# A change to a kernel

A Trainium2 kernel in raw Bass. Each change is traced through the code before it is run; then its result is given, and at the end why.

## The inputs

From the reference program:

~~~python
kernel_name = 'mk_seq_postln_d1_jaxref_r8_7db3f8'
_drawn_inputs = setup_inputs
def setup_inputs(seed: int=0):
    np.random.seed(seed)
    _w = jnp.asarray
    def _L0_attn_setup():
        import jax, jax.numpy as jnp
        import numpy as np
        N_HEADS = 16
        key = jax.random.key(seed)
        ks = jax.random.split(key, 8)
        B, T, D = (2, 256, 128)
        hd, rank = (D // N_HEADS, 32)
        std = 0.02
        inp = {'x': jax.random.normal(ks[0], (B, T, D), jnp.float32), 'Wq': jax.random.normal(ks[1], (D, D), jnp.float32) * std, 'bq': jnp.zeros((D,), jnp.float32), 'Wk': jax.random.normal(ks[2], (D, D), jnp.float32) * std, 'bk': jnp.zeros((D,), jnp.float32), 'Wv': jax.random.normal(ks[3], (D, D), jnp.float32) * std, 'bv': jnp.zeros((D,), jnp.float32), 'Wo': jax.random.normal(ks[4], (D, D), jnp.float32) * std, 'bo': jnp.zeros((D,), jnp.float32), 'U': jnp.linalg.qr(jax.random.normal(ks[5], (hd, rank), jnp.float32))[0], 'V': jnp.linalg.qr(jax.random.normal(ks[6], (hd, rank), jnp.float32))[0]}
        return inp
    _L0_attn_in = _L0_attn_setup()
    def _L0_ffn_setup():
        import jax, jax.numpy as jnp
        import numpy as np
        D_MODEL = 128
        NUM_EXPERTS = 8
        HIDDEN = 512
        TOP_K = 2
        key = jax.random.key(seed)
        ks = jax.random.split(key, 6)
        x = jax.random.normal(ks[0], (2, 128, D_MODEL), dtype=jnp.float32)
        gate_w = jax.random.normal(ks[1], (NUM_EXPERTS, D_MODEL), dtype=jnp.float32) * (1.0 / np.sqrt(D_MODEL))
        w1 = jax.random.normal(ks[2], (NUM_EXPERTS, HIDDEN, D_MODEL), dtype=jnp.float32) * (1.0 / np.sqrt(D_MODEL))
        b1 = jax.random.normal(ks[3], (NUM_EXPERTS, HIDDEN), dtype=jnp.float32) * 0.01
        w2 = jax.random.normal(ks[4], (NUM_EXPERTS, D_MODEL, HIDDEN), dtype=jnp.float32) * (1.0 / np.sqrt(HIDDEN))
        b2 = jax.random.normal(ks[5], (NUM_EXPERTS, D_MODEL), dtype=jnp.float32) * 0.01
        return {'x': x, 'gate_w': gate_w, 'w1': w1, 'b1': b1, 'w2': w2, 'b2': b2}
    _L0_ffn_in = _L0_ffn_setup()
    _d = {'L0_attn_x': _L0_attn_in['x'], 'L0_attn_Wq': _L0_attn_in['Wq'], 'L0_attn_bq': _L0_attn_in['bq'], 'L0_attn_Wk': _L0_attn_in['Wk'], 'L0_attn_bk': _L0_attn_in['bk'], 'L0_attn_Wv': _L0_attn_in['Wv'], 'L0_attn_bv': _L0_attn_in['bv'], 'L0_attn_Wo': _L0_attn_in['Wo'], 'L0_attn_bo': _L0_attn_in['bo'], 'L0_attn_U': _L0_attn_in['U'], 'L0_attn_V': _L0_attn_in['V'], 'L0_ffn_gate_w': _L0_ffn_in['gate_w'], 'L0_ffn_w1': _L0_ffn_in['w1'], 'L0_ffn_b1': _L0_ffn_in['b1'], 'L0_ffn_w2': _L0_ffn_in['w2'], 'L0_ffn_b2': _L0_ffn_in['b2']}
    _x0 = _d['L0_attn_x']
    _d['L0_attn_x'] = jax.random.normal(jax.random.fold_in(jax.random.key(seed), 1), (16, 512, 128), dtype=_x0.dtype)
    del _x0
    return _d
def setup_inputs(seed=0):
    import zlib
    import numpy as np
    out = dict(_drawn_inputs(seed))
    spreads = {'L0_attn_bq': (0.0, 0.8),
     'L0_attn_bk': (0.0, 0.8),
     'L0_attn_bv': (0.0, 0.1),
     'L0_attn_bo': (0.0, 0.1)}
    factors = {'L0_attn_Wq': 8.0,
     'L0_attn_Wk': 8.0,
     'L0_attn_Wv': 3.771,
     'L0_ffn_b1': 8.0,
     'L0_ffn_b2': 8.0}
    for name, (base, spread) in spreads.items():
        noise = np.random.default_rng([zlib.crc32(name.encode()), seed]).standard_normal(out[name].shape)
        drawn = base * np.exp(spread * noise) if base else spread * noise
        out[name] = jnp.asarray(drawn.astype(out[name].dtype))
    for name, factor in factors.items():
        out[name] = (out[name] * factor).astype(out[name].dtype)
    return out
~~~

## The kernel

This version passes the check below. Parts that the changes do not touch are left out, as marked.

~~~python
import concourse.bass as bass
from concourse import mybir
from contextlib import ExitStack
B, T, D = 16, 512, 128
H, R = 16, 8
E, HID = 8, 512
P = 128
QT = T // P
HB = HID // P
EPS = 1e-5
HG = 4
PAIRS = H // 2
# ... lines 13 to 21 left out
TILES = 2 * B * T // P + E
ROW = D + 2
TOP_STEPS = 19
V_COLS = R + 1
# ... lines 26 to 29 left out
SCALE_AT = 18
class Batch:
    def __init__(self, i, c):
        self.i, self.c = i, c
        self.parity = c % 2
    def __add__(self, d):
        return Batch(self.i, self.c + d)
    def count(self, per_batch, events):
        return self.i * (2 * per_batch) + (self.c * per_batch + events)
    def count_parity(self, per_batch, events):
        return self.i * per_batch + ((self.c // 2) * per_batch + events)
    def row(self):
        return self.i * (2 * T) + self.c * T
def is_first(b):
    return isinstance(b.i, int) and b.c == -2
def wait(engine, sem, value):
    if isinstance(value, int) and value <= 0:
        return
    engine.wait_ge(sem, value)
def build_layer(nc, x, wq, bq, wk, bk, wv, bv, wo, bo, u, v, gate_w, w1, b1, w2, b2, out):
# ... lines 50 to 53 left out
    out_rows = out.rearrange("b t d -> (b t) d")
# ... lines 55 to 57 left out
    y_d = nc.dram_tensor("y_d", (2 * B * T, D), fp32, kind="Internal").ap()
    i32 = mybir.dt.int32
    top = ExitStack()
    def sem(name):
        return top.enter_context(nc.semaphore(name))
    with top:
        def sb(name, shape, dt=fp32):
            return top.enter_context(nc.sbuf_tensor(name, shape, dt))
        ident = sb("ident", [P, P])
# ... lines 67 to 87 left out
        with att:
            def asb(name, shape, dt=fp32):
                return att.enter_context(nc.sbuf_tensor(name, shape, dt))
# ... lines 91 to 106 left out
            k_ones = asb("k_ones", [P, T], bf16)
# ... lines 108 to 110 left out
            y_sb = [asb(f"y_sb{n}", [P, T]) for n in range(2)]
            inv_sum = asb("inv_sum", [P, HG, QT, HG])
            y_norm = asb("y_norm", [P, QT, H, R])
            y_t = asb("y_t", [P, T])
            res = asb("res", [P, QT, D])
            stats = asb("stats", [P, QT, 6])
# ... lines 117 to 122 stand in the diff
            prefer = asb("prefer", [P, QT, E])
            before = asb("before", [P, P], bf16)
# ... lines 125 to 170 left out
            score_ps = [att.enter_context(nc.psum_tensor(f"score_ps{n}", [P, 2, T], fp32)) for n in range(3)]
            av_ps = att.enter_context(nc.psum_tensor("av_ps", [P, T], fp32))
            misc_ps = att.enter_context(nc.psum_tensor("misc_ps", [P, T], fp32))
# ... lines 174 to 182 left out
            with nc.Block() as block:
                @block.sync
                def _(sp):
                    for n, w in enumerate((wq, wk, wv, wo)):
                        sp.dma_start(w_nat[:, n, :], w).then_inc(w_loaded, 16)
                    for n, w in enumerate((v, u)):
                        sp.dma_start(vu[:, n, :], w).then_inc(vu_loaded, 16)
                    for n, w in enumerate((bq, bk, bv)):
                        sp.dma_start(bcols[:, n:n + 1], w.rearrange("(p a) -> p a", a=1)).then_inc(b_loaded, 16)
                    sp.dma_start(bo_b[:, :], bo.rearrange("(a n) -> a n", a=1).to_broadcast([P, D])).then_inc(bo_loaded, 16)
                    sp.dma_start(gate_n[:, :], gate_w).then_inc(gate_loaded, 16)
                    sp.dma_start(b1_n[:, :], b1.rearrange("e (h p) -> (e h) p", p=P)).then_inc(b1_loaded, 16)
                    for n in range(2):
                        sp.dma_start(x_in[n][:, :, :], x_rows[n * T:(n + 1) * T, :].rearrange("(t p) d -> p t d", p=P)).then_inc(x_loaded[n], 16)
                    sp.wait_ge(bo_loaded, 16)
                    sp.wait_ge(blanks_ready, 4)
                    for n in range(2):
                        for stack_d, row, tile in ((q_stack_d[n], MAX_POS, blank), (q_stack_d[n], POS - 1, blank),
                                                   (k_stack_d[n], MAX_POS, k_ones), (k_stack_d[n], POS - 1, blank)):
                            for a in range(2):
                                sp.dma_start(stack_d[a, row, :, :, :].rearrange("r c t -> (r c) t"),
                                             tile[a * ROWS:(a + 1) * ROWS, :]).then_inc(blanks_stored, 16)
                    sp.wait_ge(blanks_stored, 16 * 16)
                    sp.wait_ge(pads_ready, 2)
                    sp.dma_start(routed_d[E * CAP:E * CAP + P, :], pad_rows[:, :]).then_inc(pads_stored, 16)
                    sp.wait_ge(pads_stored, 16)
                @block.gpsimd
                def _(pool):
# ... lines 211 to 249 left out
                def _(pe):
                    pe.wait_ge(const_ready, 3)
                    pe.wait_ge(vu_loaded, 32)
                    for n in range(2):
                        last = nc.tensor.matmul(misc_ps[:, n * R:(n + 1) * R], rep[:, :, :].rearrange("p h d -> p (h d)"),
# ... lines 255 to 276 left out
                def _(dve):
                    dve.wait_ge(pe_setup, 1)
                    nc.vector.tensor_copy(vu_rep[:, :, :].rearrange("p a r -> p (a r)"), misc_ps[:, 0:2 * R]).then_inc(dve_setup, 1)
                    dve.wait_ge(dve_setup, 1)
                    dve.wait_ge(const_ready, 3)
                    mask_c = head_mask[:, :].rearrange("p (c a) -> p a c", a=2)
                    mask_r = head_mask[:, :].unsqueeze(2).to_broadcast([P, H, R])
                    for a in range(2):
                        nc.vector.tensor_tensor(v_rh[:, a, :, :], vu_rep[:, 0, :].unsqueeze(2).to_broadcast([P, R, PAIRS]),
                                                mask_c[:, a, :].unsqueeze(1).to_broadcast([P, R, PAIRS]), ALU.mult).then_inc(dve_setup, 1)
                    nc.vector.tensor_tensor(v_hr[:, :, :], vu_rep[:, 0, :].unsqueeze(1).to_broadcast([P, H, R]), mask_r, ALU.mult).then_inc(dve_setup, 1)
                    nc.vector.tensor_tensor(u_hr[:, :, :], vu_rep[:, 1, :].unsqueeze(1).to_broadcast([P, H, R]), mask_r, ALU.mult).then_inc(dve_setup, 1)
                    dve.wait_ge(b_loaded, 48)
                    nc.vector.tensor_copy(bv_wide[:, :], bcols[:, 2:3].to_broadcast([P, P])).then_inc(dve_setup, 1)
                    dve.wait_ge(pe_setup, 2)
                    nc.vector.tensor_copy(wo_nt[:, :], score_ps[0][:, 0, 0:P]).then_inc(dve_setup, 1)
                    nc.vector.tensor_copy(gate_t[:, :], score_ps[0][:, 1, 0:E]).then_inc(dve_setup, 1)
                    nc.vector.tensor_copy(experts[:, :, B1], score_ps[0][:, 1, E:E + E * HB].rearrange("p (e h) -> p e h", h=HB)).then_inc(dve_setup, 1)
                    dve.wait_ge(place_ready, 2)
                    nc.vector.tensor_copy(tile_no[:, :], tile_no_i[:, :]).then_inc(dve_setup, 1)
                    nc.vector.memset(one_row[:, :], 1.0).then_inc(dve_setup, 1)
                    nc.vector.tensor_copy(place_f[:, :, :], place_i[:, :, :]).then_inc(dve_setup, 1)
                    nc.vector.memset(av_ps[:, :], 0.0).then_inc(dve_setup, 1)
                @block.scalar
                def _(act):
                    act.wait_ge(pe_setup, 3)
                    for n, w in enumerate((wq_t, wk_t, wv_t)):
                        nc.scalar.activation(w[:, :], score_ps[1][:, 0, n * P:(n + 1) * P], ACT.Copy)
                    act.wait_ge(pe_setup, 4)
                    nc.scalar.activation(bq_c[:, :], score_ps[2][:, 0, 0:1], ACT.Copy, scale=SCALE)
                    nc.scalar.activation(bk_c[:, :], score_ps[2][:, 0, 1:2], ACT.Copy)
                    nc.scalar.activation(bv_b[:, :], score_ps[2][:, 0, P:2 * P], ACT.Copy)
                    act.wait_ge(pe_setup, 5)
                    nc.scalar.activation(wo_t[:, :], score_ps[2][:, 1, 0:P], ACT.Copy)
            names = ("xt_done q_done k_done v_done maxt_done yt_done ynt_done wo_done st_done sm_done av_done "
# ... lines 312 to 318 stand in the diff
            stack_loaded = [sem(f"stack_loaded{n}") for n in range(HG)]
            scattered = [sem(f"scattered{n}") for n in range(2)]
            maxrow_loaded = [sem(f"maxrow_loaded{n}") for n in range(2)]
            LOADS = 2 * 16
            MAX_LOADS = 2 * 3 * 16
            def split(engine, queue, full, parts, rest_t, zeros, part_ready, value, last_sem):
                engine.tensor_tensor(parts[:, 0, :], full, zeros, ALU.add).then_inc(part_ready, 1)
                queue.wait_ge(part_ready, value(1))
                engine.tensor_tensor(rest_t, full, parts[:, 0, :], ALU.subtract).then_inc(part_ready, 1)
                queue.wait_ge(part_ready, value(2))
                engine.tensor_tensor(parts[:, 1, :], rest_t, zeros, ALU.add).then_inc(part_ready, 1)
                queue.wait_ge(part_ready, value(3))
                engine.tensor_tensor(parts[:, 2, :], rest_t, parts[:, 1, :], ALU.subtract).then_inc(last_sem, 1)
            def split_q(engine, queue, n):
                queue.wait_ge(S["q_sb"], n.count(1, 1))
                wait(queue, S["parts_stored"], n.count(16 * STORES, 0))
                wait(queue, S["split_done"], n.count(2, 0))
                split(engine, queue, q_f[:, :], q_parts, rest[:, :], zeros[:, :], S["qpart_ready"], lambda k: n.count(3, k), S["split_done"])
            def split_k(engine, queue, n):
                queue.wait_ge(S["k_sb"], n.count(1, 1))
                queue.wait_ge(S["split_done"], n.count(2, 1))
                split(engine, queue, k_f[:, :], k_parts, rest[:, :], zeros[:, :], S["kpart_ready"], lambda k: n.count(3, k), S["split_done"])
# ... lines 341 to 352 stand in the diff
                def _(pe):
                    def body(b, cur, nxt, proj, prev, prev2):
                        n1, n2, p1, p2 = b + 1, b + 2, b + -1, b + -2
                        def misc(s):
                            if s == 1 and cur:
                                wait(pe, S["red_done"], b.count(STEPS, STEPS))
                                if prev:
# ... lines 360 to 369 left out
                            if s == 5 and proj:
                                pe.wait_ge(x_loaded[n2.parity], n2.count_parity(16, 16))
# ... lines 372 to 377 left out
                                for t in range(QT):
                                    last = nc.tensor.transpose(misc_ps[:, t * P:(t + 1) * P], x_in[n2.parity][:, t, :], ident[:, :])
                                last.then_inc(S["xt_done"], 1)
                            if s == 7 and prev:
# ... lines 382 to 384 left out
                                for t in range(QT):
                                    last = nc.tensor.transpose(misc_ps[:, t * P:(t + 1) * P], y_norm[:, t, :, :].rearrange("p h r -> p (h r)"), ident[:, :])
# ... lines 387 to 392 left out
                            if s == 11 and prev:
# ... lines 394 to 396 left out
                                for t in range(QT):
                                    last = nc.tensor.matmul(misc_ps[:, t * P:(t + 1) * P], y_t[:, t * P:(t + 1) * P], wo_t[:, :], start=True, stop=True)
# ... lines 399 to 410 left out
                            if s == 17 and prev2:
# ... lines 412 to 420 left out
                                for t in range(QT + 1):
                                    for k in range(t):
                                        last = nc.tensor.matmul(misc_ps[:, t * E:(t + 1) * E], ones[:, :], chosen_any[p2.parity][:, k, :],
# ... lines 424 to 428 left out
                            if s == 19 and nxt:
# ... lines 430 to 434 left out
                                for t in range(QT):
                                    last = nc.tensor.matmul(misc_ps[:, t * P:(t + 1) * P], x_t[n1.parity][:, t * P:(t + 1) * P], wv_t[:, :], start=True, stop=True)
# ... lines 437 to 450 left out
                            if s == 25 and prev:
# ... lines 452 to 458 left out
                                for t in range(QT):
                                    last = nc.tensor.transpose(misc_ps[:, t * P:(t + 1) * P], rows[p1.parity][0][:, t, 0:D], ident[:, :])
                                last.then_inc(S["x1t_done"], 1)
                            if s == 27 and prev:
                                pe.wait_ge(S["x1t_sb"], p1.count(1, 1))
                                for t in range(QT):
                                    last = nc.tensor.matmul(misc_ps[:, t * E:(t + 1) * E], x1_t[:, t * P:(t + 1) * P], gate_t[:, :], start=True, stop=True)
# ... lines 466 to 474 left out
                        def y_transpose(n, hg):
                            pe.wait_ge(S["y_ready"], n.count(HG, hg + 1))
                            for t in range(QT):
                                last = nc.tensor.transpose(misc_ps[:, t * P:(t + 1) * P], y_sb[hg % 2][:, t * P:(t + 1) * P], ident[:, :])
                            last.then_inc(S["yt_done"], 1)
                        def av(n, j):
# ... lines 481 to 486 left out
                            for g in range(HG):
                                last = nc.tensor.matmul(av_ps[32 * g:32 * g + V_COLS, :], v_one[n.parity][:, kb, HG * hg + g, :],
# ... lines 489 to 491 left out
                        def scores(s):
# ... lines 493 to 506 left out
                            for a in range(2):
                                at = slice(a * ROWS, (a + 1) * ROWS)
                                last = nc.tensor.matmul(score_ps[2 * s % 3][:, a, :], k_stack[b.parity][at, c, kb * P:(kb + 1) * P],
                                                        q_stack[b.parity][at, c, :], start=True, stop=True, tile_position=(a * ROWS, 0))
                            last.then_inc(S["st_done"], 1)
                        def maxima(s):
# ... lines 513 to 521 left out
                            for a in range(2):
                                at = slice(a * ROWS, (a + 1) * ROWS)
                                last = nc.tensor.matmul(score_ps[(2 * s + 1) % 3 if cur else s % 2][:, a, :], q_stack[n1.parity][at, c, g * P:(g + 1) * P],
                                                        k_stack[n1.parity][at, c, :], start=True, stop=True, tile_position=(a * ROWS, 0))
                            last.then_inc(S["sm_done"], 1)
# ... lines 527 to 529 left out
                        def transpose_expert(e):
# ... lines 531 to 533 left out
                            for h in range(HB):
                                nc.tensor.transpose(score_ps[2][:, 0, h * P:(h + 1) * P], w1_n[:, e * HB + h, :], ident[:, :])
                                last = nc.tensor.transpose(score_ps[2][:, 1, h * P:(h + 1) * P], w2_n[:, e, h * P:(h + 1) * P], ident[:, :])
                            last.then_inc(experts_ps, 1)
# ... lines 538 to 549 left out
                    schedule(pe, body)
                @block.scalar
                def _(act):
                    def body(b, cur, nxt, proj, prev, prev2):
                        n1, n2, p1, p2 = b + 1, b + 2, b + -1, b + -2
                        def y_out(n, hg):
# ... lines 556 to 561 stand in the diff
                            nc.scalar.activation(experts[:, e, W2], score_ps[2][:, 1, :], ACT.Copy).then_inc(experts_copied, 1)
                        for s in range(STEPS):
                            if nxt and not cur and s in EXPERT_AT:
                                copy_expert(EXPERT_AT.index(s))
                            if s == 1 and prev:
                                y_out(p1, 3)
                            if s == 6 and proj:
                                act.wait_ge(S["xt_done"], n2.count(1, 1))
                                wait(act, S["v_done"], b.count(1, 1))
                                nc.scalar.activation(x_t[n2.parity][:, :], misc_ps[:, :], ACT.Copy).then_inc(S["xt_sb"], 1)
                            if s == 8 and prev:
# ... lines 573 to 575 left out
                            if s == 10 and proj:
                                act.wait_ge(S["q_done"], n2.count(1, 1))
                                wait(act, S["split_done"], n1.count(2, 1))
                                nc.scalar.activation(q_f[:, :], misc_ps[:, :], ACT.Identity, bias=bq_c[:, :], scale=SCALE).then_inc(S["q_sb"], 1)
                            if s == 16 and proj:
# ... lines 581 to 586 stand in the diff
                                nc.scalar.activation(x1_t[:, :], misc_ps[:, :], ACT.Copy).then_inc(S["x1t_sb"], 1)
                            if s == 30 and prev:
                                act.wait_ge(S["logits_sb"], p1.count(1, 1))
                                nc.scalar.activation(exps[:, :, :], logits[:, :, :], ACT.Exp).then_inc(S["exps_sb"], 1)
                            if s == 31 and prev:
                                act.wait_ge(S["x1_ready"], p1.count(QT, QT))
                                nc.scalar.activation(rows[p1.parity][1][:, :, 0:D], rows[p1.parity][0][:, :, 0:D], ACT.Copy).then_inc(S["copied"], 1)
# ... lines 594 to 602 left out
                def _(dve):
                    def body(b, cur, nxt, proj, prev, prev2):
                        n1, n2, p1, p2 = b + 1, b + 2, b + -1, b + -2
                        def neg(n, half):
                            dve.wait_ge(S["maxt_done"], n.count(2, half + 1))
                            wait(dve, S["maxsplit_done"], n.count(2, half - 1))
                            nc.vector.tensor_scalar(neg_max[half][:, :], misc_ps[0:HALF, 0:P], -1.0, None, ALU.mult).then_inc(S["negmax_sb"], 1)
                        def y_normalise(n, hg):
                            dve.wait_ge(S["yt_done"], n.count(HG, hg + 1))
                            ps = misc_ps[:, :].rearrange("p (t g c) -> p t g c", t=QT, g=HG)
                            nc.vector.reciprocal(inv_sum[:, hg, :, :], ps[:, :, :, R]).then_inc(S["yn_inv"], 1)
                            dve.wait_ge(S["yn_inv"], n.count(HG, hg + 1))
                            wait(dve, S["ynt_done"], n.count(1, 0))
                            nc.vector.tensor_tensor(y_norm[:, :, HG * hg:HG * hg + HG, :], ps[:, :, :, 0:R],
                                                    inv_sum[:, hg, :, :].unsqueeze(3).to_broadcast([P, QT, HG, R]), ALU.mult).then_inc(S["yn_sb"], 1)
# ... lines 618 to 623 stand in the diff
                            for t in range(QT):
                                nc.vector.bn_stats(stats[:, t, :], res[:, t, :]).then_inc(S["stats_ready"], 1)
# ... lines 626 to 637 stand in the diff
                            ch, rw = chosen[n.parity], rows[n.parity]
                            if k == 0:
# ... lines 640 to 644 left out
                            elif k == 1:
                                step = nc.vector.tensor_tensor(logits[:, :, :], lg, wide(top_logit), ALU.subtract)
# ... lines 647 to 708 left out
                        for s in range(STEPS):
# ... lines 710 to 719 left out
                            if s == 4 and prev:
                                y_normalise(p1, 3)
                            if s == 12 and prev:
# ... lines 723 to 725 left out
                            if s == 20 and nxt:
                                dve.wait_ge(S["v_done"], n1.count(1, 1))
                                wait(dve, S["av_done"], b.count(STEPS // 2, 0))
# ... lines 729 to 736 stand in the diff
                                neg(n1, 0)
                            if s == 28 and prev:
# ... lines 739 to 742 left out
                            if s == 31 and prev:
# ... lines 744 to 778 left out
                def _(pool):
                    def body(b, cur, nxt, proj, prev, prev2):
# ... lines 781 to 798 left out
                            nc.gpsimd.tensor_tensor(var_eps[:, :], mean_var[:, :, 1], eps_t[:, :], ALU.add).then_inc(S["vareps_ready"], 1)
                            pool.wait_ge(S["vareps_ready"], p1.count(1, 1))
                            wait(pool, S["x1_ready"], p1.count(QT, 0))
                            nc.gpsimd.tensor_tensor(rstd[:, :], var_eps[:, :], neg_half[:, :], ALU.pow).then_inc(S["rstd_ready"], 1)
# ... lines 803 to 818 left out
                def _(sp):
                    def body(b, cur, nxt, proj, prev, prev2):
# ... lines 821 to 841 left out
                        if proj and not is_first(b) and not is_first(p1):
                            wait(sp, S["xt_done"], b.count(1, 1))
                            sp.dma_start(x_in[n2.parity][:, :, :], tokens(x_rows, n2)).then_inc(x_loaded[n2.parity], 16)
# ... lines 845 to 847 left out
                        if cur:
                            wait(sp, S["xbo_ready"], p1.count(1, 0))
                            sp.dma_start(x_res[b.parity][:, :, :], tokens(x_rows, b)).then_inc(xres_loaded[b.parity], 16)
                            max_rows(b, 1)
                        if proj:
                            sp.wait_ge(S["split_done"], n2.count(2, 1))
                            store_parts(q_stack_d[n2.parity], q_parts, Q_PLACES)
                            sp.wait_ge(S["split_done"], n2.count(2, 2))
# ... lines 856 to 864 left out
                        if is_first(b):
                            sp.dma_start(w1_n, w1.rearrange("e (h p) d -> p (e h) d", p=P)).then_inc(experts_loaded, 16)
                            sp.dma_start(w2_n, w2.rearrange("e d h -> d e h")).then_inc(experts_loaded, 16)
                            sp.dma_start(experts[:, :, B2], b2.rearrange("(a e) d -> a e d", a=1).to_broadcast([P, E, D])).then_inc(b2_loaded, 16)
                    schedule(sp, body)
                    sp.wait_ge(b2_loaded, 16)
                    sp.wait_ge(table_step, 1)
                    for e in range(E):
                        end = sp.value_load(next_row_i[0:1, e:e + 1], min_val=e * CAP, max_val=e * CAP + B * T)
                        sp.dma_start(routed_d[bass.ds(end, P), :], pad_rows[:, :]).then_inc(pads_stored, 16)
# ... lines 875 to 886 stand in the diff
            hidden = [msb(f"hidden{n}", [P, HB, P]) for n in range(4)]
            hidden_r = [msb(f"hidden_r{n}", [P, HB, P]) for n in range(4)]
            y_bias = [msb(f"y_bias{n}", [P, D]) for n in range(2)]
            weight = [msb(f"weight{n}", [P, 1]) for n in range(RING)]
            place = [msb(f"place{n}", [P, 1], i32) for n in range(RING)]
            half_x = [msb(f"half_x{n}", [P, D]) for n in range(4)]
            y_out = [msb(f"y_out{n}", [P, D]) for n in range(RING)]
            up_ps = [moe.enter_context(nc.psum_tensor(f"up_ps{n}", [P, HID], fp32)) for n in range(4)]
            down_ps = [moe.enter_context(nc.psum_tensor(f"down_ps{n}", [P, D], fp32)) for n in range(2)]
            xt_ps = [moe.enter_context(nc.psum_tensor(f"xt_ps{n}", [P, P], fp32)) for n in range(2)]
            names = "xt_done xt_out w_copied up_done biased relu_out down_done y_bias_done half_done y_done"
# ... lines 898 to 903 stand in the diff
                with engine.Fori(1, TILES // RING - 1) as i:
                    for u in range(RING):
                        step(i, u)
                for u in range(RING):
                    step(TILES // RING - 1, u)
            def before_last(i, u):
                return (i, u - 2) if u >= 2 else (i - 1, u + RING - 2)
            with nc.Block() as block:
                @block.sync
                def _(sp):
                    def load(i, u):
                        row = sp.value_load(tile_row[0:1, bass.ds(i * RING + u, 1)], min_val=0, max_val=E * CAP)
                        wait(sp, M["half_done"], i * RING + (u - 7))
                        sp.dma_start(x_rows_sb[u][:, :], routed_d[bass.ds(row, P), :]).then_inc(rows_loaded[u], 16)
# ... lines 918 to 923 stand in the diff
                        pe.wait_ge(rows_loaded[u], i * 16 + 16)
                        nc.tensor.transpose(xt_ps[u % 2][:, :], x_rows_sb[u][:, 0:D], ident[:, :]).then_inc(M["xt_done"], 1)
                    def up(i, u):
# ... lines 927 to 929 left out
                        for h in range(HB):
                            last = nc.tensor.matmul(up_ps[u % 4][:, h * P:(h + 1) * P], w_cur[u][:, h * P:(h + 1) * P], xt_sb[u % 2][:, :],
                                                    start=True, stop=True)
                        last.then_inc(M["up_done"], 1)
                    def down(i, u):
                        pe.wait_ge(M["relu_out"], i * RING + (u + 1))
                        for h in range(HB):
                            last = nc.tensor.matmul(down_ps[u % 2][:, :], hidden_r[u % 4][:, h, :],
                                                    w_cur[u][:, HID + h * D:HID + (h + 1) * D],
                                                    start=(h == 0), stop=(h == HB - 1))
                        last.then_inc(M["down_done"], 1)
                    def step(i, u):
# ... lines 942 to 944 left out
                        has_next = not (isinstance(i, int) and i == TILES // RING - 1 and u == RING - 1)
# ... lines 946 to 950 left out
                    x_transpose(0, 0)
                    loop_tiles(pe, step)
# ... lines 953 to 958 stand in the diff
                        e = act.value_load(tile_expert[0:1, bass.ds(i * RING + u, 1)], min_val=0, max_val=E - 1)
                        wait(act, M["y_bias_done"], i * RING + (u - 7))
                        nc.scalar.activation(w_cur[u][:, :], experts[:, bass.ds(e, 1), :].rearrange("p a h -> p (a h)"),
                                             ACT.Copy).then_inc(M["w_copied"], 1)
                    def step(i, u):
                        if not (isinstance(i, int) and i == TILES // RING - 1 and u + W_AHEAD >= RING):
                            copy_w(*((i, u + W_AHEAD) if u + W_AHEAD < RING else (i + 1, u + W_AHEAD - RING)))
                        act.wait_ge(M["biased"], i * RING + (u + 1))
                        nc.scalar.activation(hidden_r[u % 4][:, :, :], hidden[u % 4][:, :, :], ACT.Relu).then_inc(M["relu_out"], 1)
# ... lines 968 to 973 stand in the diff
                        dve.wait_ge(M["xt_done"], i * RING + (u + 1))
                        wait(dve, y_scattered[u], i * 16)
                        nc.vector.tensor_copy(weight[u][:, :], x_rows_sb[u][:, D:D + 1])
                        nc.vector.tensor_copy(place[u][:, :], x_rows_sb[u][:, D + 1:ROW].bitcast(i32))
                        nc.vector.tensor_copy(xt_sb[u % 2][:, :], xt_ps[u % 2][:, :]).then_inc(M["xt_out"], 1)
                    def y(i, u):
# ... lines 980 to 985 left out
                        nc.vector.scalar_tensor_tensor(y_out[u][:, :], y_bias[u % 2][:, :], weight[u][:, :], half_x[u % 4][:, :],
                                                       ALU.mult, ALU.add).then_inc(M["y_done"], 1)
                    def step(i, u):
# ... lines 989 to 995 left out
                        nc.vector.tensor_tensor(hidden[u % 4][:, :, :], up_ps[u % 4][:, :].rearrange("p (h t) -> p h t", t=P),
# ... lines 997 to 1000 left out
                    x_out(0, 0)
# ... lines 1002 to 1007 stand in the diff
                        pool.wait_ge(M["xt_out"], i * RING + (u + 1))
                        wait(pool, M["y_done"], done)
                        nc.gpsimd.tensor_tensor(half_x[u % 4][:, :], x_rows_sb[u][:, 0:D], halves[:, :].to_broadcast([P, D]),
                                                ALU.mult).then_inc(M["half_done"], 1)
                    def scatter(u):
                        nc.gpsimd.indirect_dma_start(y_d, bass.IndirectOffsetOnAxis(ap=place[u][:, :], axis=0),
                                                     y_out[u][:, :], None, bounds_check=2 * B * T - 1, oob_is_err=False).then_inc(y_scattered[u], 16)
                    def step(i, u):
                        ni, nu = (i, u + 1) if u < RING - 1 else (i + 1, 0)
                        if isinstance(i, int) and i == TILES // RING - 1 and u == RING - 1:
                            pool.wait_ge(M["y_done"], TILES - 1)
                        else:
                            halve(ni, nu, i * RING + u)
                        if not (isinstance(i, int) and i == 0 and u == 0):
                            scatter((u - 1) % RING)
                    halve(0, 0, 0)
# ... lines 1024 to 1096 stand in the diff
                            pool.wait_ge(F["out"], (b - 1) * QT)
# ... lines 1098 to 1112 stand in the diff
    import numpy as np
    import concourse.bacc as bacc
# ... lines 1115 to 1117 left out
    for name in _INS:
        a = np.ascontiguousarray(inputs[name])
        arrays[name] = a
        args.append(nc.dram_tensor(name, a.shape, mybir.dt.from_np(a.dtype), kind="ExternalInput").ap())
# ... lines 1122 to 1124 left out
~~~

## The check

Each version is built for the chip and then run in the instruction-level simulator with its race detector on. The run must end, and the outputs must be finite and agree with the reference within bounds. A version can fail by a data race, a semaphore race, a deadlock, NaN or inf, wrong values, a read of memory that it has not written, or a refusal by the build. The simulator fills memory that was never written with NaN and refuses most reads of bytes that still belong to an earlier tile.

## Change 1, to the kernel above

~~~diff
--- before.py
+++ after.py
@@ -117,6 +117,7 @@
             mean_var = asb("mean_var", [P, QT, 2])
             var_eps = asb("var_eps", [P, QT])
             rstd = asb("rstd", [P, QT])
+            shift = asb("shift", [P, QT])
             rows = [[asb(f"rows{n}_{w}", [P, QT, ROW]) for w in range(2)] for n in range(2)]
             x1_t = asb("x1_t", [P, T])
             gate_t = asb("gate_t", [P, E])
@@ -312,7 +313,7 @@
                      "xt_sb q_sb k_sb ynt_sb y_ready exp_done "
                      "x1t_done x1t_sb logits_done logits_sb exps_sb top_step choice_done rank_done slot_step place_out place_next copied "
                      "red_done negmax_sb yn_inv yn_sb v_sb res_ready stats_ready mv_ready x1_ready "
-                     "qpart_ready kpart_ready maxpart_ready vareps_ready split_done maxsplit_done xbo_ready rstd_ready "
+                     "qpart_ready kpart_ready maxpart_ready vareps_ready shift_ready split_done maxsplit_done xbo_ready rstd_ready "
                      "parts_stored")
             S = {n: sem(n) for n in names.split()}
             xres_loaded = [sem(f"xres_loaded{n}") for n in range(2)]
@@ -341,12 +342,7 @@
             def schedule(engine, body):
                 def flags(n):
                     return 0 <= n < B, 0 <= n + 1 < B, n + 2 < B, 0 <= n - 1 < B, 0 <= n - 2 < B
-                for n in range(-2, 3):
-                    body(Batch(0, n), *flags(n))
-                with engine.Fori(1, B // 2 - 2) as i:
-                    for c in (1, 2):
-                        body(Batch(i, c), *flags(2 + c))
-                for n in range(B - 3, B + 2):
+                for n in range(-2, B + 2):
                     body(Batch(0, n), *flags(n))
             with nc.Block() as block:
                 @block.tensor
@@ -556,6 +552,12 @@
                             act.wait_ge(S["av_done"], n.count(16, 4 * hg + 4))
                             wait(act, S["yt_done"], n.count(HG, hg - 1))
                             nc.scalar.activation(y_sb[hg % 2][:, :], av_ps[:, :], ACT.Copy).then_inc(S["y_ready"], 1)
+                        def scale_out(n, t):
+                            if t == 0:
+                                act.wait_ge(S["shift_ready"], n.count(1, 1))
+                                wait(act, scattered[n.parity], n.count_parity(8 * 16, 0))
+                            nc.scalar.activation(rows[n.parity][0][:, t, 0:D], res[:, t, :], ACT.Identity, bias=shift[:, t:t + 1],
+                                                 scale=rstd[:, t:t + 1]).then_inc(S["x1_ready"], 1)
                         def copy_expert(e):
                             act.wait_ge(experts_ps, e + 1)
                             nc.scalar.activation(experts[:, e, W1], score_ps[2][:, 0, :], ACT.Copy).then_inc(experts_copied, 1)
@@ -581,6 +583,8 @@
                                 act.wait_ge(S["k_done"], n2.count(1, 1))
                                 wait(act, S["split_done"], n1.count(2, 2))
                                 nc.scalar.activation(k_f[:, :], misc_ps[:, :], ACT.Identity, bias=bk_c[:, :]).then_inc(S["k_sb"], 1)
+                            if SCALE_AT < s <= SCALE_AT + QT and prev:
+                                scale_out(p1, s - SCALE_AT - 1)
                             if s == 26 and prev:
                                 act.wait_ge(S["x1t_done"], p1.count(1, 1))
                                 wait(act, S["logits_done"], p1.count(1, 0))
@@ -618,6 +622,7 @@
                         def layernorm(n):
                             dve.wait_ge(S["wo_done"], n.count(1, 1))
                             dve.wait_ge(S["xbo_ready"], n.count(1, 1))
+                            wait(dve, S["x1_ready"], n.count(QT, 0))
                             nc.vector.tensor_tensor(res[:, :, :].rearrange("p t d -> p (t d)"), misc_ps[:, :],
                                                     x_bo[:, :, :].rearrange("p t d -> p (t d)"), ALU.add).then_inc(S["res_ready"], 1)
                             dve.wait_ge(S["res_ready"], n.count(1, 1))
@@ -626,12 +631,11 @@
                         def moments(n):
                             for t in range(QT):
                                 nc.vector.bn_aggr(mean_var[:, t, :], stats[:, t, :]).then_inc(S["mv_ready"], 1)
-                        def scale_out(n, t):
-                            if t == 0:
-                                dve.wait_ge(S["rstd_ready"], n.count(1, 1))
-                                wait(dve, scattered[n.parity], n.count_parity(8 * 16, 0))
-                            nc.vector.tensor_scalar(rows[n.parity][0][:, t, 0:D], res[:, t, :], mean_var[:, t, 0:1], rstd[:, t:t + 1],
-                                                    ALU.subtract, ALU.mult).then_inc(S["x1_ready"], 1)
+                        def shift_out(n):
+                            dve.wait_ge(S["rstd_ready"], n.count(1, 1))
+                            wait(dve, S["x1_ready"], n.count(QT, 0))
+                            nc.vector.scalar_tensor_tensor(shift[:, :], mean_var[:, :, 0], -1.0, rstd[:, :],
+                                                           ALU.mult, ALU.mult).then_inc(S["shift_ready"], 1)
                         def choose(n, k):
                             lg = misc_ps[:, 0:QT * E].rearrange("p (t e) -> p t e", e=E)
                             wide = lambda t: t[:, :].unsqueeze(2).to_broadcast([P, QT, E])
@@ -729,8 +733,8 @@
                                 nc.vector.tensor_tensor(v_one[n1.parity][:, :, :, 0:R], misc_ps[:, :].rearrange("p (t h r) -> p t h r", t=QT, h=H),
                                                         bv_b[:, :].rearrange("p (h r) -> p h r", h=H).unsqueeze(1).to_broadcast([P, QT, H, R]),
                                                         ALU.add).then_inc(S["v_sb"], 1)
-                            if SCALE_AT <= s < SCALE_AT + QT and prev:
-                                scale_out(p1, s - SCALE_AT)
+                            if s == SCALE_AT and prev:
+                                shift_out(p1)
                             if s == 22 and cur:
                                 y_normalise(b, 1)
                             if s == 24 and nxt:
@@ -875,12 +879,13 @@
                     sp.wait_ge(pads_stored, 16 + 16 * E)
                     for n in range(2):
                         sp.wait_ge(scattered[n], B // 2 * 8 * 16)
-        moe, fin = ExitStack(), ExitStack()
+        moe = ExitStack()
         with moe:
             def msb(name, shape, dt=fp32):
                 return moe.enter_context(nc.sbuf_tensor(name, shape, dt))
             RING = 8
             W_AHEAD = 3
+            OUTS = 8
             x_rows_sb = [msb(f"x_rows_sb{n}", [P, ROW]) for n in range(RING)]
             xt_sb = [msb(f"xt_sb{n}", [P, P]) for n in range(2)]
             w_cur = [msb(f"w_cur{n}", [P, B2.stop]) for n in range(RING)]
@@ -898,6 +903,20 @@
             M = {n: sem("moe_" + n) for n in names.split()}
             rows_loaded = [sem(f"rows_loaded{n}") for n in range(RING)]
             y_scattered = [sem(f"y_scattered{n}") for n in range(RING)]
+            y_in = [msb(f"y_in{n}", [P, QT, 2, D]) for n in range(B)]
+            f_stats = [msb(f"f_stats{n}", [P, QT, 6]) for n in range(2)]
+            f_mv = [msb(f"f_mv{n}", [P, QT, 2]) for n in range(2)]
+            f_ve = [msb(f"f_ve{n}", [P, QT]) for n in range(2)]
+            f_rstd = [msb(f"f_rstd{n}", [P, QT]) for n in range(2)]
+            f_shift = [msb(f"f_shift{n}", [P, QT]) for n in range(2)]
+            f_out = [msb(f"f_out{n}", [P, QT, D]) for n in range(OUTS)]
+            sum_ps = [ps[:, :].rearrange("p (t d) -> p t d", d=D) for ps in up_ps]
+            F = {n: sem("fin_" + n) for n in "sum stats mv ve rstd shift out".split()}
+            f_loaded = [sem(f"f_loaded{n}") for n in range(B)]
+            f_stored = [sem(f"f_stored{n}") for n in range(OUTS)]
+            def load_y(engine, b):
+                engine.dma_start(y_in[b][:, :, :, :].rearrange("p t w d -> p (t w d)"),
+                                 y_d[b * 2 * T:(b + 1) * 2 * T, :].rearrange("(p n) d -> p (n d)", p=P)).then_inc(f_loaded[b], 16)
             def loop_tiles(engine, step):
                 for u in range(RING):
                     step(0, u)
@@ -918,6 +937,14 @@
                     loop_tiles(sp, load)
                     for n in range(RING):
                         sp.wait_ge(y_scattered[n], 16 * (TILES // RING))
+                    for b in range(0, B, 2):
+                        load_y(sp, b)
+                    for b in range(B):
+                        sp.wait_ge(F["out"], (b + 1) * QT)
+                        sp.dma_start(out_rows[b * T:(b + 1) * T, :].rearrange("(p n) d -> p (n d)", p=P),
+                                     f_out[b % OUTS][:, :, :].rearrange("p t d -> p (t d)")).then_inc(f_stored[b % OUTS], 16)
+                    for n in range(OUTS):
+                        sp.wait_ge(f_stored[n], 16 * (B // OUTS))
                 @block.tensor
                 def _(pe):
                     def x_transpose(i, u):
@@ -953,6 +980,14 @@
                     for u in (RING - 2, RING - 1):
                         pe.wait_ge(M["y_bias_done"], TILES - RING + u - 1)
                         down(TILES // RING - 1, u)
+                    for b in range(B):
+                        pe.wait_ge(f_loaded[b], 16)
+                        if b >= 4:
+                            pe.wait_ge(F["out"], (b - 3) * QT)
+                            pe.wait_ge(F["stats"], (b - 3) * QT)
+                        for w in range(2):
+                            last = nc.tensor.matmul(sum_ps[b % 4], ident[:, :], y_in[b][:, :, w, :], start=(w == 0), stop=(w == 1))
+                        last.then_inc(F["sum"], 1)
                 @block.scalar
                 def _(act):
                     def copy_w(i, u):
@@ -968,6 +1003,17 @@
                     for u in range(W_AHEAD):
                         copy_w(0, u)
                     loop_tiles(act, step)
+                    for n in range(RING):
+                        act.wait_ge(y_scattered[n], 16 * (TILES // RING))
+                    for b in range(1, B, 2):
+                        load_y(act, b)
+                    for b in range(B):
+                        act.wait_ge(F["shift"], b + 1)
+                        if b >= OUTS:
+                            act.wait_ge(f_stored[b % OUTS], 16 * (b // OUTS))
+                        for t in range(QT):
+                            nc.scalar.activation(f_out[b % OUTS][:, t, :], sum_ps[b % 4][:, t, :], ACT.Identity, bias=f_shift[b % 2][:, t:t + 1],
+                                                 scale=f_rstd[b % 2][:, t:t + 1]).then_inc(F["out"], 1)
                 @block.vector
                 def _(dve):
                     def x_out(i, u):
@@ -1002,6 +1048,25 @@
                     loop_tiles(dve, step)
                     for u in (RING - 2, RING - 1):
                         y(TILES // RING - 1, u)
+                    def shift_of(b):
+                        dve.wait_ge(F["rstd"], b + 1)
+                        if b >= 2:
+                            dve.wait_ge(F["out"], (b - 1) * QT)
+                        nc.vector.scalar_tensor_tensor(f_shift[b % 2][:, :], f_mv[b % 2][:, :, 0], -1.0, f_rstd[b % 2][:, :],
+                                                       ALU.mult, ALU.mult).then_inc(F["shift"], 1)
+                    for b in range(B):
+                        dve.wait_ge(F["sum"], b + 1)
+                        if b >= 2:
+                            dve.wait_ge(F["mv"], (b - 1) * QT)
+                            dve.wait_ge(F["shift"], b - 1)
+                        for t in range(QT):
+                            nc.vector.bn_stats(f_stats[b % 2][:, t, :], sum_ps[b % 4][:, t, :]).then_inc(F["stats"], 1)
+                        if b:
+                            shift_of(b - 1)
+                        dve.wait_ge(F["stats"], (b + 1) * QT)
+                        for t in range(QT):
+                            nc.vector.bn_aggr(f_mv[b % 2][:, t, :], f_stats[b % 2][:, t, :]).then_inc(F["mv"], 1)
+                    shift_of(B - 1)
                 @block.gpsimd
                 def _(pool):
                     def halve(i, u, done):
@@ -1024,73 +1089,6 @@
                     loop_tiles(pool, step)
                     pool.wait_ge(M["y_done"], TILES)
                     scatter(RING - 1)
-        with fin:
-            def fsb(name, shape, dt=fp32):
-                return fin.enter_context(nc.sbuf_tensor(name, shape, dt))
-            y_in = [fsb(f"y_in{n}", [P, QT, 2, D]) for n in range(4)]
-            f_stats = [fsb(f"f_stats{n}", [P, QT, 6]) for n in range(2)]
-            f_mv = [fsb(f"f_mv{n}", [P, QT, 2]) for n in range(2)]
-            f_ve = [fsb(f"f_ve{n}", [P, QT]) for n in range(2)]
-            f_rstd = [fsb(f"f_rstd{n}", [P, QT]) for n in range(2)]
-            f_shift = [fsb(f"f_shift{n}", [P, QT]) for n in range(2)]
-            f_out = [fsb(f"f_out{n}", [P, QT, D]) for n in range(4)]
-            sum_ps = [fin.enter_context(nc.psum_tensor(f"sum_ps{n}", [P, QT, D], fp32)) for n in range(4)]
-            F = {n: sem("fin_" + n) for n in "sum stats mv ve rstd shift out".split()}
-            f_loaded = [sem(f"f_loaded{n}") for n in range(4)]
-            f_stored = [sem(f"f_stored{n}") for n in range(4)]
-            with nc.Block() as block:
-                @block.sync
-                def _(sp):
-                    def load(b):
-                        if b >= 4:
-                            sp.wait_ge(F["sum"], b - 3)
-                        sp.dma_start(y_in[b % 4][:, :, :, :].rearrange("p t w d -> p (t w d)"),
-                                     y_d[b * 2 * T:(b + 1) * 2 * T, :].rearrange("(p n) d -> p (n d)", p=P)).then_inc(f_loaded[b % 4], 16)
-                    def store(b):
-                        sp.wait_ge(F["out"], (b + 1) * QT)
-                        sp.dma_start(out_rows[b * T:(b + 1) * T, :].rearrange("(p n) d -> p (n d)", p=P),
-                                     f_out[b % 4][:, :, :].rearrange("p t d -> p (t d)")).then_inc(f_stored[b % 4], 16)
-                    for b in range(4):
-                        load(b)
-                    for b in range(B):
-                        if b + 4 < B:
-                            load(b + 4)
-                        store(b)
-                    for n in range(4):
-                        sp.wait_ge(f_stored[n], 16 * (B // 4))
-                @block.tensor
-                def _(pe):
-                    for b in range(B):
-                        pe.wait_ge(f_loaded[b % 4], 16 * (b // 4 + 1))
-                        if b >= 4:
-                            pe.wait_ge(F["out"], (b - 3) * QT)
-                            pe.wait_ge(F["stats"], (b - 3) * QT)
-                        for w in range(2):
-                            last = nc.tensor.matmul(sum_ps[b % 4][:, :, :], ident[:, :], y_in[b % 4][:, :, w, :], start=(w == 0), stop=(w == 1))
-                        last.then_inc(F["sum"], 1)
-                @block.vector
-                def _(dve):
-                    def shift_of(b):
-                        dve.wait_ge(F["rstd"], b + 1)
-                        if b >= 2:
-                            dve.wait_ge(F["out"], (b - 1) * QT)
-                        nc.vector.scalar_tensor_tensor(f_shift[b % 2][:, :], f_mv[b % 2][:, :, 0], -1.0, f_rstd[b % 2][:, :],
-                                                       ALU.mult, ALU.mult).then_inc(F["shift"], 1)
-                    for b in range(B):
-                        dve.wait_ge(F["sum"], b + 1)
-                        if b >= 2:
-                            dve.wait_ge(F["mv"], (b - 1) * QT)
-                            dve.wait_ge(F["shift"], b - 1)
-                        for t in range(QT):
-                            nc.vector.bn_stats(f_stats[b % 2][:, t, :], sum_ps[b % 4][:, t, :]).then_inc(F["stats"], 1)
-                        if b:
-                            shift_of(b - 1)
-                        dve.wait_ge(F["stats"], (b + 1) * QT)
-                        for t in range(QT):
-                            nc.vector.bn_aggr(f_mv[b % 2][:, t, :], f_stats[b % 2][:, t, :]).then_inc(F["mv"], 1)
-                    shift_of(B - 1)
-                @block.gpsimd
-                def _(pool):
                     for b in range(B):
                         pool.wait_ge(F["mv"], (b + 1) * QT)
                         if b >= 2:
@@ -1098,15 +1096,6 @@
                         nc.gpsimd.tensor_tensor(f_ve[b % 2][:, :], f_mv[b % 2][:, :, 1], eps_t[:, :], ALU.add).then_inc(F["ve"], 1)
                         pool.wait_ge(F["ve"], b + 1)
                         nc.gpsimd.tensor_tensor(f_rstd[b % 2][:, :], f_ve[b % 2][:, :], neg_half[:, :], ALU.pow).then_inc(F["rstd"], 1)
-                @block.scalar
-                def _(act):
-                    for b in range(B):
-                        act.wait_ge(F["shift"], b + 1)
-                        if b >= 4:
-                            act.wait_ge(f_stored[b % 4], 16 * (b // 4))
-                        for t in range(QT):
-                            nc.scalar.activation(f_out[b % 4][:, t, :], sum_ps[b % 4][:, t, :], ACT.Identity, bias=f_shift[b % 2][:, t:t + 1],
-                                                 scale=f_rstd[b % 2][:, t:t + 1]).then_inc(F["out"], 1)
 _INS = ["L0_attn_x", "L0_attn_Wq", "L0_attn_bq", "L0_attn_Wk", "L0_attn_bk", "L0_attn_Wv", "L0_attn_bv", "L0_attn_Wo",
         "L0_attn_bo", "L0_attn_U", "L0_attn_V", "L0_ffn_gate_w", "L0_ffn_w1", "L0_ffn_b1", "L0_ffn_w2", "L0_ffn_b2"]
 def kernel(**inputs):
~~~

### Trace

1. Hunks in order.
- New SBUF `shift` [P, QT] in attention.
- New semaphore `shift_ready`.
- `schedule` loses its `Fori` and runs `range(-2, B + 2)`.
- ACT gains `scale_out`, writing `rows[..][0]` at s 19 to 22.
- DVE `layernorm` gains a wait on `x1_ready`.
- DVE `scale_out` becomes `shift_out`, at s 18.
- `fin` goes. Its buffers move into `moe`: `y_in` x16, `f_out` x8, small pairs, `sum_ps` as views of `up_ps`, `F`, `f_loaded` x16, `f_stored` x8.
- SP, PE, ACT, DVE and Pool append the final phase to their MoE streams. The old final block, with the barrier in front of it, is deleted.

2. Schedule. Old coverage: n = -2..2, then `Batch(i, c)` with i = 1..5 and c = 1, 2, giving 2i + c = 3..12, then 13..17. New: -2..17. For n = 7 the old form was i=3, c=1: `count(4, 4)` = 3*8 + 4 + 4 = 32. The new form gives 7*4 + 4 = 32. `count_parity(16, 16)`: old 3*16 + 0 + 16 = 64, new (7//2)*16 + 16 = 64. Parity is 1 in both. `row()`: 3*1024 + 512 = 3584 = 7*512. For n = 12, flags from 2 + c = 4 are all true, and 12 + 2 < 16 is true as well. `is_first` holds only for c = -2. Same work, same values.

3. Can ACT read `shift` or `rstd` early? Pool raises `rstd_ready`, DVE waits `n.count(1, 1)` and writes `shift` with `shift_ready`, and ACT waits `shift_ready` at t = 0. For n = 0 the value is 1, for n = 5 it is 6, for n = 15 it is 16. The read of `mean_var` on DVE follows its own `bn_aggr`, whose completion reaches it through the Pool chain that produced `rstd`. Closed.

4. Reuse in the next batch. `rstd`: Pool waits `x1_ready` at `p1.count(QT, 0)`, which is now ACT's last read. `shift`: DVE waits the same count. `res`: the new `wait(dve, S["x1_ready"], n.count(QT, 0))` sits before the add; at n = 1 it asks for 4, at n = 15 for 60, and ACT gives 4 per batch. `mean_var`: the next `moments` follows that wait, which implies that both Pool's and DVE's reads are over. All four buffers are covered.

5. `rows` and the lost DVE wait on `scattered`. ACT now waits `n.count_parity(8 * 16, 0)`: 0 for n = 0 and 1, 128 for n = 2, 896 for n = 15. But does DVE write the weight and place columns of `rows` while an old scatter still reads them? DVE reaches `choose(n)` on logits. Those come from `x1_t`, made from the transpose of `rows[..][0]`, which PE reads only after ACT's `x1_ready` (the PE wait line is left out, and the change does not touch it). ACT's first `x1_ready` of n follows its `scattered` wait, so the order reaches DVE through PE. ACT's copy into `rows[..][1]` at s 31 is later on the engine that waited. PE's old reads of `rows[..][0]` ended before `x1t_done`, which ACT waited for at s 26 of the earlier body. Closed by the chain.

6. Deadlock in attention? ACT at s 19 needs DVE s 18, which needs Pool's rstd, which needs the moments made after s 12. DVE's next V step at s 20 is behind s 18 and needs PE s 19. PE s 25 needs ACT s 22. `layernorm` in body b needs ACT s 22 of body b - 1. No printed edge points from those earlier steps to a later ACT step.

7. Legality. ACTIVATE takes [P, 1] pointer bias and scale from SBUF. The Trainium skill, in "ScalarE: Activation LUTs", gives func(scale * in + bias), so rstd*res - mean*rstd is the normalised value. `scalar_tensor_tensor` has two SBUF inputs, both full-height tiles starting at partition 0, with an immediate -1.0. Good.

8. `up_ps` reuse without the barrier. PE's first sum writes `up_ps[0]` while DVE might still read it for `hidden`? PE waits `f_loaded[0]`. That DMA is issued after SP waits every `y_scattered[n]` at 16*(136/8) = 272. Each scatter follows `y_done`, and the last one waits `TILES` = 136 y results, which depend on every `hidden`. So all reads of `up_ps` precede. Each up tile is 512 fp32 = 2 KiB, one bank per view, and `start` on w = 0 opens each group.

9. DRAM `y_d`: 17 scatters for each of 8 slots raise 272. SP waits all eight before even loads, and ACT waits all eight before odd loads. The semaphores `f_loaded[b]` are one per load, so full 16 means landed, in accordance with the skill's DMA page. `y_in[b]` has one writer, with no reuse.

10. Final loop. b = 0: sum 1, stats 4, mv 4. b = 1: stats, then `shift_of(0)` on rstd 1. ACT b = 0 waits shift 1 and raises out to 4. PE b = 4 waits out 4 and stats 4, so bank 0 is free from both readers. b = 15: PE waits out 48 and stats 48; ACT waits shift 16, raised by `shift_of(15)`, which waits out 56. ACT b = 8 waits `f_stored[0]` at 16, from SP's store 0, which waits out 4. End: each `f_stored` is 32 = 16*(16//8). ACT(b) needs sum b+1, which needs out (b - 3) * QT; no cycle. ACT reads the bank of b only after the stats of b are done, while DVE is on other banks.

11. Pool: its final loop now follows `scatter(RING - 1)` in the same function. It waits `F["mv"]`, and its two constants were already usable in `fin`, so they outlive `att`.

12. Space. `y_in` 16*4096 = 65536, `f_out` 8*2048 = 16384, small about 350. MoE: `w_cur` about 37 KB, `hidden` pair 16384, `x_rows_sb` 4160, others about 8.3 KB. That is about 148 KB, plus `experts` about 37 KB: near 185 KB against roughly 213 KB usable. The other outer tiles are left out, so the total cannot be formed. Semaphores grow by 17; the visible lists stay under the 256 on the core, of which some are reserved.

13. Weighing. The riskiest new access is the sum matmul into `up_ps`, with no direct wait on DVE. It is closed by `sp.wait_ge(y_scattered[n], 16 * (TILES // RING))` followed by `f_loaded`. The `rows` columns in step 5 close through the logits chain. What remains is the unseen part of the SBUF total. The forecast is a pass.

Verdict before the run: it passes the check (chance of passing: 84 in 100).

### Result

The version passed the check. It also gave the right result on a Trainium2 chip.

## Why change 1 passed

A near version failed with a semaphore race:

~~~text
SemaphoreRace: PE (I-13711) waits for semaphore $213 f_loaded0 >= 16, which can be met by SP (I-13328) (incremented it to 16) and also by SP (I-13332) (incremented it to 48): on hardware the wait may pass after either.
~~~

From that version to this one:

~~~diff
--- before.py
+++ after.py
@@ -913,9 +913,9 @@
             sum_ps = [ps[:, :].rearrange("p (t d) -> p t d", d=D) for ps in up_ps]
             F = {n: sem("fin_" + n) for n in "sum stats mv ve rstd shift out".split()}
-            f_loaded = [sem(f"f_loaded{n}") for n in range(4)]
-            f_stored = [sem(f"f_stored{n}") for n in range(4)]
+            f_loaded = [sem(f"f_loaded{n}") for n in range(B)]
+            f_stored = [sem(f"f_stored{n}") for n in range(OUTS)]
             def load_y(engine, b):
                 engine.dma_start(y_in[b][:, :, :, :].rearrange("p t w d -> p (t w d)"),
-                                 y_d[b * 2 * T:(b + 1) * 2 * T, :].rearrange("(p n) d -> p (n d)", p=P)).then_inc(f_loaded[b % 4], 16)
+                                 y_d[b * 2 * T:(b + 1) * 2 * T, :].rearrange("(p n) d -> p (n d)", p=P)).then_inc(f_loaded[b], 16)
             def loop_tiles(engine, step):
                 for u in range(RING):
@@ -943,7 +943,7 @@
                         sp.wait_ge(F["out"], (b + 1) * QT)
                         sp.dma_start(out_rows[b * T:(b + 1) * T, :].rearrange("(p n) d -> p (n d)", p=P),
-                                     f_out[b % OUTS][:, :, :].rearrange("p t d -> p (t d)")).then_inc(f_stored[b % 4], 16)
-                    for n in range(4):
-                        sp.wait_ge(f_stored[n], 16 * (B // 4))
+                                     f_out[b % OUTS][:, :, :].rearrange("p t d -> p (t d)")).then_inc(f_stored[b % OUTS], 16)
+                    for n in range(OUTS):
+                        sp.wait_ge(f_stored[n], 16 * (B // OUTS))
                 @block.tensor
                 def _(pe):
@@ -982,5 +982,5 @@
                         down(TILES // RING - 1, u)
                     for b in range(B):
-                        pe.wait_ge(f_loaded[b % 4], 16 * (b // 4 + 1))
+                        pe.wait_ge(f_loaded[b], 16)
                         if b >= 4:
                             pe.wait_ge(F["out"], (b - 3) * QT)
@@ -1011,5 +1011,5 @@
                         act.wait_ge(F["shift"], b + 1)
                         if b >= OUTS:
-                            act.wait_ge(f_stored[b % 4], 16 * ((b - OUTS) // 4 + 1))
+                            act.wait_ge(f_stored[b % OUTS], 16 * (b // OUTS))
                         for t in range(QT):
                             nc.scalar.activation(f_out[b % OUTS][:, t, :], sum_ps[b % 4][:, t, :], ACT.Identity, bias=f_shift[b % 2][:, t:t + 1],
~~~

The easiest place to break was the final loads. Each `y_in[b]` now has its own buffer, so SP issues `load_y` for b = 0, 2, ..., 14 back to back with no wait between them.

The near version kept four semaphores, so loads 0, 4, 8 and 12 all raised `f_loaded[0]`. PE's `>= 16` for batch 0 could be met by a mixture of increments from different loads. The message names SP I-13328 (to 16) and I-13332 (to 48), likely loads 0 and 8. The rule is in the message, and the Trainium skill's DMA page agrees: two DMAs in flight on one semaphore can fill each other's count.

Here `f_loaded = [sem(f"f_loaded{n}") for n in range(B)]` with `pe.wait_ge(f_loaded[b], 16)` leaves one load per semaphore. In the kernel before the change, four were enough because `load(b)` waited `F["sum"]` at `b - 3`, so the previous load on that semaphore had already been consumed.

The stores had the same pattern: with eight `f_out` and four `f_stored`, stores 0 and 4 could be in flight together; the message does not name this. With `f_stored[b % OUTS]`, store 8 needs ACT's output 8, which waited for store 0 to reach 16.

The `up_ps` reuse holds through `y_scattered` at 272 before any load.

The trace in hindsight. The forecast was right. Step 9 decided it: one `f_loaded[b]` per load, full 16 means landed, which is exactly what the near version lacked. Step 10 traced the store side, batch 8 waiting for `f_stored[0]` at 16 and 32 at the end. The recount gives 17 scatters per slot (272), 17 more semaphores, and about 148,064 bytes for the MoE tiles, as stated. Steps 5 and 6 rested partly on left-out lines: PE's wait before the `rows` transpose, the writes in `choose`, and the moments' place. Step 12 could not form the full SBUF total; the successful build settles that doubt, and the chip run gave the right result.

To carry over. When a change gives DMAs more buffers and drops or loosens the wait that spaced them, check each wait that counts only some of the transfers raising its semaphore: an increment that it does not count must be ordered after the wait or after the increments that it counts, or the wait can be met by the wrong transfer. Here one semaphore per buffer gives that.
